# A change to a kernel

A Trainium2 kernel in raw Bass. Each change is traced through the code before it is run; then its result is given, and at the end why.

## The inputs

The reference program's inputs, by name, type and shape:

~~~text
x: float32 [2, 1024, 256]
ctx_1024: float32 [2, 77, 256]
mask_Bx1xSxS2_bk1: bool [2, 1, 1024, 77]
mask_Bx1xSxS2_ik1: int32 [2, 1, 1024, 77]
mask_BxSxS2_ik1: int32 [2, 1024, 77]
mask_BxS2_bf1: bool [2, 77]
L0_xattn_Wq: float32 [256, 256]
L0_xattn_bq: float32 [256]
L0_xattn_Wk: float32 [256, 256]
L0_xattn_bk: float32 [256]
L0_xattn_Wv: float32 [256, 256]
L0_xattn_bv: float32 [256]
L0_xattn_Wo: float32 [256, 256]
L0_xattn_bo: float32 [256]
L0_ffn_gate_w: float32 [8, 256]
L0_ffn_gate_b: float32 [8]
L0_ffn_expert_w: float32 [8, 256, 256]
L0_ffn_expert_b: float32 [8, 256]
L1_xattn_wq: float32 [256, 256]
L1_xattn_wk: float32 [256, 256]
L1_xattn_wv: float32 [256, 256]
L1_xattn_wo: float32 [256, 256]
L1_xattn_bo: float32 [256]
L1_ffn_rhs: float32 [256, 256]
L2_xattn_gamma: float32 [256]
L2_xattn_beta: float32 [256]
L2_ffn_gate_weight: float32 [8, 256]
L2_ffn_e_score_correction_bias: float32 [8]
L2_ffn_gate_proj: float32 [8, 128, 256]
L2_ffn_up_proj: float32 [8, 128, 256]
L2_ffn_down_proj: float32 [8, 256, 128]
L3_xattn_Wq: float32 [256, 1024]
L3_xattn_Wk: float32 [256, 256]
L3_xattn_Wv: float32 [256, 256]
L3_xattn_Wo: float32 [1024, 256]
L3_xattn_rel_pos_bias: float32 [16, 768]
L3_ffn_router_w: float32 [256, 8]
L3_ffn_router_b: float32 [8]
L3_ffn_w1: float32 [8, 256, 1024]
L3_ffn_b1: float32 [8, 1024]
L3_ffn_w2: float32 [8, 1024, 256]
L3_ffn_b2: float32 [8, 256]
L3_ffn_ow1: float32 [256, 1024]
L3_ffn_ob1: float32 [1024]
L3_ffn_ow2: float32 [1024, 256]
L3_ffn_ob2: float32 [256]
~~~

## The kernel

This version passes the check below. Parts that the changes do not touch are left out, as marked.

~~~python
import numpy as np
import concourse.bass as bass
from concourse import mybir
from contextlib import ExitStack
F32 = mybir.dt.float32
F32R = mybir.dt.float32r
BF16 = mybir.dt.bfloat16
I32 = mybir.dt.int32
U8 = mybir.dt.uint8
ALU = mybir.AluOpType
ACT = mybir.ActivationFunctionType
AX = mybir.AxisListType
P = 128
NT = 16
TB = 8
D = 256
CL = 77
HC = 8 * CL
QC = 4 * CL
NEG = -float(2 ** 50)
MAGIC = 12582912.0
NJ = 23
CAP = 320
OVER = 2048 - CAP
NS3 = 8 * CAP + OVER
BLK0 = [0, 1, 3, 4, 6]
BLKN = [2, 3, 2, 3, 2]
C_IDX = 0
C_THR = 8
C_TRI = 16
C_END = 80
C_E320 = 264
C_KIND = 272
C_VIND = 276
C_IDX4 = 531
C_ALL = 535
class Token:
    __slots__ = ("sem", "v", "t")
    def __init__(self):
        self.sem, self.v, self.t = None, None, None
class Steps:
    def __init__(self):
        self.ops, self.held = [], {}
        self.bus = 0.0
    def moved(self, start, n):
        self.bus = max(self.bus, start + 1100.0) + n / 360
        return self.bus + 900.0
class Lane:
    def __init__(self, sem, box):
        self.sem, self.n, self.prog, self.seen, self.box = sem, 0, [], {}, box
        self.t = 0.0
    def wait(self, *toks):
        for k in toks:
            if k is None:
                continue
            if isinstance(k, list):
                self.wait(*k)
                continue
            self.box.held.setdefault(self, []).append(k)
    def put(self, cost, fn, counter=None, late=0.0):
        tok = Token() if counter is not None else None
        self.box.ops.append((self, self.box.held.pop(self, []), cost, fn, counter, tok, late))
        return tok
    def quiet(self, cost, fn):
        self.put(cost, fn)
    def own(self):
        self.n += 1
        return self.sem, self.n, 1
    def do(self, cost, fn, late=120.0):
        return self.put(cost, fn, self.own, late)
    def commit(self, op):
        _, waits, cost, fn, counter, tok, late = op
        start = self.t
        for k in waits:
# ... lines 75 to 85 left out
    def play(self, eng):
        for kind, a, *b in self.prog:
            if kind == 0:
                eng.wait_ge(a, b[0])
            else:
                i = a(eng)
                if b[0] is not None and i is not None:
                    i.then_inc(b[0], b[1])
class Ring:
    def __init__(self, n):
        self.q = [(i, []) for i in range(n)]
    def get(self):
        while not self.q:
            yield
        return self.q.pop(0)
    def free(self, i, *toks):
        self.q.append((i, list(toks)))
    def after(self, *toks):
        self.q = [(i, t + list(toks)) for i, t in self.q]
def bc(ap, dims):
    return bass.AP(tensor=ap.tensor, offset=ap.offset, ap=[list(ap.ap[0])] + [list(d) for d in dims])
def build_model(nc, I, out, last=8):
    ctx = ExitStack()
    with ctx:
        def sb(name, shape, dt=F32):
            return ctx.enter_context(nc.sbuf_tensor("s_" + name, shape, dt))
        def under(name, cols, skip=0):
            with nc.sbuf_tensor("s_" + name + "_skip", [P, skip], F32) if skip else ExitStack():
                with nc.sbuf_tensor("s_" + name, [P, cols], F32R) as t:
                    return t
        def sem(name):
            return ctx.enter_context(nc.semaphore("q_" + name))
        box = Steps()
        PE, AC, DV, PO, SP = (Lane(sem(n), box) for n in ("pe", "act", "dve", "pool", "sp"))
        ps = ctx.enter_context(nc.psum_tensor("ps", [P, 8, 512], F32))
        X = sb("X", [P, NT, D])
        XN = sb("XN", [P, NT, D])
        XNT = sb("XNT", [P, 2, 2, 512])
        KS0 = under("KS0", 2464)
        KQ = sb("KQ", [P, 2464])
        PB = sb("PB", [P, 3, 640])
        PT = sb("PT", [P, 2, 640])
        ATT = sb("ATT", [P, 2, D])
        OT = sb("OT", [P, 2, 2, 128])
# ... lines 130 to 136 left out
        CT = sb("CT", [P, 2, 2, CL])
        CTS = sb("CTS", [P, 2, 2, CL])
        CN = sb("CN", [P, 2, D + 1])
        CST = sb("CST", [P, C_ALL])
        ROPE = sb("ROPE", [P, TB, 2, 64])
        IDN = sb("IDN", [P, P])
        SELF = sb("SELF", [P, 640])
        VAUG = sb("VAUG", [P, 2, 16, 17])
        XS = sb("XS", [P, 2, D])
        XST = sb("XST", [P, 2, 2, 128])
        YB = sb("YB", [P, 3, D])
        GA = sb("GA", [P, 4, D])
        HB = sb("HB", [P, 2, 2, 128])
        HT = sb("HT", [P, 2, 128])
        LG = sb("LG", [P, 2, 8, 8])
        RT = sb("RT", [P, 2, 12, 64])
        RV = sb("RV", [P, 2, 24, 8])
        SLOT = sb("SLOT", [P, 2, 2, 8], I32)
        EIDF = sb("EIDF", [P, 2, 24])
        EID = sb("EID", [P, 2, 24], I32)
        CNT3 = sb("CNT3", [1, 12], I32)
        ST = sb("ST", [P, 4, 24])
        SM = sb("SM", [P, 4, 32])
        SMI = sb("SMI", [P, 4, 4], I32)
        MX = sb("MX", [P, 4, 8])
        REC = sb("REC", [P, 4, 8])
        ONES = sb("ONES", [33, P], F32R)
        BR = sb("BR", [33, 2560], F32R)
        MKR = sb("MKR", [97, 4096], BF16)
        MK = MKR[0:CL, :].rearrange("p (l n) -> p l n", l=2)
        MROW = MKR[96:97, 0:2 * QC].rearrange("p (b n) -> p b n", b=2)
        ZROW = MKR[96:97, 1024:1160]
        SELB = sb("SELB", [CL, QC], BF16)
        UB = sb("UB", [P, P], BF16)
        OB = sb("OB", [P, P], BF16)
        MB = sb("MB", [P, 2, 84], BF16)
        RSQ = sb("RSQ", [P, 2, 256], BF16)
        RSC = sb("RSC", [P, 256])
        LSC = sb("LSC", [P, 2, 4, 4])
        GB = sb("GB", [P, 32])
        GBET = sb("GBET", [P, 2, D])
        QB = sb("QB", [P, 2])
        KB = sb("KB", [P, 4])
        GW = sb("GW", [P, 3, 2, 8])
        B1 = sb("B1", [P, 9, 8])
        xs_d = [nc.dram_tensor(f"xs{b}", [NJ * P, D], F32, kind="Internal").ap() for b in range(2)]
        ys_d = [nc.dram_tensor(f"ys{b}", [NJ * P, D], F32, kind="Internal").ap() for b in range(2)]
        xs3_d = nc.dram_tensor("xs3", [NS3, D], F32, kind="Internal").ap()
        ys3_d = nc.dram_tensor("ys3", [NS3, D], F32, kind="Internal").ap()
        def cst(col, dims, parts=P):
            return bc(CST[0:parts, col:col + 1], dims)
        T = {}
        counts = {}
        dsem = {}
        def arrives(key):
            if key not in dsem:
                dsem[key] = sem("d_" + key)
            def counter():
                counts[key] = counts.get(key, 0) + 16
                return dsem[key], counts[key], 16
            return counter
        def dma(lane, key, o, i, cost=480.0):
            n = 4
            for st, c in o.ap:
                n *= c
            return lane.put(cost, lambda e: e.dma_start(o, i), arrives(key), lambda t: box.moved(t, n))
        some = {}
        def each(key, n, tok):
            some.setdefault(key, []).append(tok)
            if len(some[key]) == n:
                T[key] = some.pop(key)
        def need(*key):
            key = key if len(key) > 1 else key[0]
            while key not in T:
                yield
            return T[key]
        tok = None
        for g in range(4):
            T["x", 0, g] = dma(SP, f"x{g}", X[:, 4 * g:4 * g + 4, :], I["x"][4 * g:4 * g + 4].rearrange("t p d -> p t d"))
            if g == 0:
                dma(SP, "cst", CST[:, :], I["cst"])
                dma(SP, "cst", IDN[:, :], I["idn"])
                dma(SP, "cst", SELF[0:CL, :], I["sel"])
                dma(SP, "cst", CT[:, 0, :, :], I["ctxT"][0].rearrange("(k p) c -> p k c", p=P))
                T["cst"] = dma(SP, "cst", CT[:, 1, :, :], I["ctxT"][1].rearrange("(k p) c -> p k c", p=P))
        W0 = R1[:, 0:2048].rearrange("p (w k n) -> p w k n", w=4, k=2)
        W1 = R1[:, 2048:4096].rearrange("p (w k n) -> p w k n", w=4, k=2)
        KS = [r[:, :].rearrange("p (s g n) -> p s g n", s=2, g=4) for r in (KS0, KS1)]
        VX = [R1[:, 4096 + 1020 * b:5116 + 1020 * b].rearrange("p (h k n) -> p h k n", h=2, k=5) for b in range(2)]
        QS = [r[:, :].rearrange("p (g n) -> p g n", g=4) for r in (QS0, QS1)]
        QT = KQ[:, 0:2048].rearrange("p (a b n) -> p a b n", a=2, b=2)
        WQ3 = R1[:, 0:2048].rearrange("p (k n) -> p k n", k=2)
        VWO = R1[:, 2048:7168].rearrange("p (b h k n) -> p b h k n", b=2, h=2, k=5)
        KBD = R1[:, 7168:8400].rearrange("p (b g n) -> p b g n", b=2, g=4)
        EW = R2[:, 0:4096].rearrange("p (k e n) -> p k e n", k=2, e=8)
        GU = R2[:, 0:4096].rearrange("p (k e n) -> p k e n", k=2, e=8)
        DN = R2[:, 4096:6144].rearrange("p (e n) -> p e n", e=8)
        VTF = R3[:, 0:2560].rearrange("p (o h n) -> p o h n", o=2, h=2)
        RB = R3[:, 0:2464].rearrange("p (s n) -> p s n", s=2)
        WO3 = R4[:, 0:2048].rearrange("p (r n) -> p r n", r=8)
        QRT = R4[:, 0:2048].rearrange("p (s n) -> p s n", s=4)
        WK3 = QT[:, 0, 0, :].rearrange("p (k n) -> p k n", k=2)
        WV3 = QT[:, 0, 1, :].rearrange("p (k n) -> p k n", k=2)
        KR = QT[:, 1, :, :]
        for w, n in enumerate(("L0_Wk", "L0_Wv", "L0_Wq", "L0_Wo")):
            T["w0", w] = dma(SP, f"w0{w}", W0[:, w], I[n].rearrange("(k p) n -> p k n", p=P))
        dma(SP, "vec", QB[:, :], I["bq"])
        dma(SP, "vec", KB[:, :], I["bk"])
        BVR = GA[0:1, 0, :]
        dma(SP, "vec", BVR, I["bv"])
        MKI = YB[0:CL, :, :].rearrange("p s d -> p (s d)").bitcast(I32)[:, 0:512]
        MKU = MKI.bitcast(U8)
        dma(SP, "vec", MKI, I["m0T"])
        RAW = GA[0:1, 1:3, :]
        T["vec"] = dma(SP, "vec", RAW, I["bo01"])
        dma(SP, "cst2", UB_F := XS[:, 0, 0:128], I["umat"])
        dma(SP, "cst2", ROPE[:, :, :, :], I["rope"])
        dma(SP, "cst2", GB[:, 0:8], I["gb0"].partition_broadcast(P))
        dma(SP, "cst2", GB[:, 8:16], I["cb2"].partition_broadcast(P))
        dma(SP, "cst2", GB[:, 16:24], I["rb3"].partition_broadcast(P))
        dma(SP, "cst2", GBET[:, 0, :], I["gamma"].partition_broadcast(P))
        dma(SP, "cst2", GBET[:, 1, :], I["beta"].partition_broadcast(P))
        for k, n in enumerate(("gw0", "gw2", "rw3")):
            dma(SP, "cst2", GW[:, k], I[n].rearrange("(k p) e -> p k e", p=P))
        dma(SP, "cst2", B1[:, :, :], I["b1"])
        dma(SP, "cst2", CN[0:CL, 0, 0:D], I["ctx"][0])
        T["cst2"] = dma(SP, "cst2", CN[0:CL, 1, 0:D], I["ctx"][1])
        sco = Ring(2)
        gen = Ring(4)
        rXNT, rQT, rPB, rPT, rATT, rOT = Ring(2), Ring(2), Ring(3), Ring(2), Ring(2), Ring(2)
        rST, rMX, rREC = Ring(4), Ring(4), Ring(4)
        rXS, rXST, rYB, rHB, rHT = Ring(2), Ring(2), Ring(3), Ring(2), Ring(2)
        def bank(g, cols=512, parts=P, off=0):
            return ps[0:parts, 4 + g, off:off + cols]
        def mm(o, l, r, start, stop, n, dt="f", mark=False, tp=None):
            cost = {"f": max(4 * n / 2.4, 214.0), "r": max(n / 2.4, 107.0), "b": max(n / 2.4, 30.0)}[dt]
            f = lambda e: e.matmul(o, l, r, start=start, stop=stop)
            if mark:
                return PE.do(cost, f, late=230.0)
            PE.quiet(cost, f)
        def tr(o, i, parts=P, mark=False):
            f = lambda e: e.transpose(o, i, IDN[0:parts, 0:parts])
            if mark:
                return PE.do(107.0, f, late=230.0)
            PE.quiet(107.0, f)
        def act(o, i, fn, n, **kw):
            return AC.do(50 + n / 1.2 + 45 * len(kw), lambda e: e.activation(o, i, fn, **kw))
        def tt(o, a, b_, op, n):
            return DV.do(65 + n / 0.96, lambda e: e.tensor_tensor(o, a, b_, op=op))
        def ts(o, a, s1, s2, op0, op1, n):
            cost = 65 + n / 0.96 + (0 if isinstance(s1, float) else 62)
            return DV.do(cost, lambda e: e.tensor_scalar(o, a, s1, s2, op0=op0, op1=op1)) if op1 is not None else \
                DV.do(cost, lambda e: e.tensor_scalar(o, a, s1, None, op0=op0))
        def stt(o, a, s, b_, op0, op1, n):
            return DV.do(65 + n / 0.96 + (0 if isinstance(s, float) else 62), lambda e: e.scalar_tensor_tensor(o, a, s, b_, op0=op0, op1=op1))
        def red(o, a, op, n, negate=False):
            return DV.do(65 + n / 0.96, lambda e: e.tensor_reduce(o, a, axis=AX.X, op=op, negate=negate))
        def vcopy(o, a, n):
            return DV.do(65 + n / 0.96, lambda e: e.tensor_copy(o, a))
        def recip(o, a, n):
            return DV.do(65 + 6.4 * n, lambda e: e.reciprocal(o, a))
        def pts(o, a, s1, s2, op0, op1, n):
            return PO.do(200 + n / 1.2, lambda e: e.tensor_scalar(o, a, s1, s2, op0=op0, op1=op1))
        def ptt(o, a, b_, op, n):
            return PO.do(150 + 2.5 * n / 1.2, lambda e: e.tensor_tensor(o, a, b_, op=op))
        def consts():
            Z = XST[:, :, :, :].rearrange("p a b c -> p (a b c)")
            z = DV.do(300, lambda e: e.memset(Z, 0.0))
            SP.wait(z)
            for k, (d, n) in enumerate(((xs_d[0], NJ * 2 * P), (xs_d[1], NJ * 2 * P), (xs3_d, NS3 * 2))):
                full = n // 2 // P * 2 * P
                T["zero", k] = dma(SP, f"z{k}", d[0:full // 2, :].rearrange("(p r) d -> p (r d)", p=P), bc(Z[:, 0:1], [[0, full // 2 // P], [1, 256]]))
                if full < n:
                    T["zero", k] = dma(SP, f"z{k}", d[full // 2:, :], Z[0:(n - full) // 2, 0:256])
            rXST.after(T["zero", 0], T["zero", 1], T["zero", 2])
            yield
            DV.wait(T["cst"])
            DV.do(100, lambda e: e.memset(PB[:, :, HC:640], 0.0))
            DV.do(100, lambda e: e.memset(CN[0:CL, :, D:D + 1], 1.0))
            DV.do(100, lambda e: e.memset(VAUG[0:CL, :, :, 16:17], 1.0))
            T["sel"] = vcopy(SELB[:, :], SELF[0:CL, 0:QC], QC)
            DV.do(100, lambda e: e.memset(ZROW, 0.0))
            DV.do(100, lambda e: e.memset(MB[:, :, :], 0.0))
            DV.do(100, lambda e: e.memset(OB[:, :], 1.0))
            T["zbr"] = DV.do(100, lambda e: e.memset(BR[:, :].bitcast(F32), 0.0))
            ONF = HB[0:33, 0, 0, :]
            o = DV.do(100, lambda e: e.memset(ONF, 1.0))
            DV.wait(o)
            T["ones"] = o = vcopy(ONES[:, :], ONF, P)
            rHB.after(o)
            yield
            DV.wait(T["vec"])
            T["mk", 0] = ts(MK[:, 0, :], MKU, NEG, None, ALU.mult, None, 2048)
            rYB.after(T["mk", 0])
            h = vcopy(BR[0:1, 2048:2560], RAW, 512)
            DV.wait(h, o)
            T["br", 0] = tt(BR[32:33, 2048:2560], RAW.rearrange("p s d -> p (s d)"), BR[0:1, 2048:2560].bitcast(F32), ALU.subtract, 512)
            yield
            DV.wait(T["cst2"])
            T["cst2b"] = vcopy(UB[:, :], UB_F, P)
            rXS.after(T["cst2b"])
            T["cts"] = ts(CTS[:, :, :, :], CT[:, :, :, :], 1.0 / 16, None, ALU.mult, None, 308)
            yield
        def ln4(src, toks, dst, wfree):
            s, fr = yield from rST.get()
            DV.wait(fr, toks)
            sm = SM[:, s]
            for i in range(4):
                a = DV.do(335, lambda e, i=i: e.bn_stats(ST[:, s, 6 * i:6 * i + 6], src[:, i, :]))
            yield
            DV.wait(a)
            for i in range(4):
                a = DV.do(75, lambda e, i=i: e.bn_aggr(sm[:, 2 * i:2 * i + 2], ST[:, s, 6 * i:6 * i + 6]))
            yield
            mean, var = bc(sm[:, 0:1], [[2, 4]]), bc(sm[:, 1:2], [[2, 4]])
            ve, y, a_, b_, nm, h = (sm[:, 8 + 4 * k:12 + 4 * k] for k in range(6))
            DV.wait(a)
            k = ts(ve, var, 0.0, 1e-5, ALU.max, ALU.add, 4)
            DV.wait(k)
            yield
            w = ts(h, ve, -0.5, None, ALU.mult, None, 4)
            k = ts(SMI[:, s, :], ve.bitcast(I32), 1, None, ALU.logical_shift_right, None, 4)
            DV.wait(k, w)
            yield
            k = ts(y.bitcast(I32), SMI[:, s, :], -1.0, float(0x5F3759DF), ALU.mult, ALU.add, 4)
            DV.wait(k)
            yield
            for _ in range(3):
                k = tt(a_, y, y, ALU.mult, 4)
                DV.wait(k)
                yield
                k = tt(b_, a_, h, ALU.mult, 4)
                DV.wait(k)
                yield
                k = stt(y, b_, 1.5, y, ALU.add, ALU.mult, 4)
                DV.wait(k)
                yield
            k = stt(nm, mean, -1.0, y, ALU.mult, ALU.mult, 4)
            AC.wait(wfree, k)
            yield
            for i in range(4):
                k = act(dst[:, i, :], src[:, i, :], ACT.Identity, 256, scale=y[:, i:i + 1], bias=nm[:, i:i + 1])
            rST.free(s, k)
            yield
            return k
        xfree = {}
        def xn_chunk(b, c, layer):
            t0 = 8 * b + 4 * c
            toks = []
            if layer == 0:
                toks.append((yield from need("x", 0, 2 * b + c)))
            else:
                for t in range(t0, t0 + 4):
                    toks.append((yield from need("x", layer, t)))
            k = yield from ln4(X[:, t0:t0 + 4, :], toks, XN[:, t0:t0 + 4, :], xfree.get((b, c), []))
            T["xn", layer, b, c] = k
            return k
# ... lines 394 to 409 left out
            return s, done, pt
        WA = [W0, W1]
        def kv01(l, b):
            yield from need("sel")
            w = WA[l]
            old, oldv = [], []
            if l == 1:
                for c in range(2):
                    old += yield from need("qdone", 0, b, c)
                oldv = yield from need("pvdone", 0, b)
            e, ef = yield from rPB.get()
            g, gf = yield from gen.get()
            PE.wait(gf, T["cst"], (yield from need(f"w{l}", 0)))
            for q in range(4):
                for k in range(2):
# ... lines 425 to 427 left out
            if l == 0:
                DV.wait(p, ef, T["vec"])
                a = tt(rest.rearrange("p (g c) -> p g c", g=4), bank(g, QC).rearrange("p (g c) -> p g c", g=4), bc(KB[:, 0:1], [[1, 4], [0, CL]]), ALU.add, QC)
                gen.free(g, a)
# ... lines 432 to 441 left out
            yield
            DV.wait(a, T["cst"], old)
            for j, part in enumerate((held, rest.bitcast(F32R))):
                a = tt(KS[b][:, j].rearrange("p g (i c) -> p g i c", c=CL), bc(part[:, 0:1], [[CL, 4], [0, 4], [1, CL]]), cst(C_KIND, [[0, 4], [1, 4], [0, CL]]), ALU.mult, 4 * QC)
            rPB.free(e, a)
            T["kx", l, b] = a
            yield
            g, gf = yield from gen.get()
            PE.wait(gf, (yield from need(f"w{l}", 1)), T["vec"], (yield from need("ones")))
            for k in range(2):
                p = mm(bank(g, D, CL), CT[:, b, k, :], w[:, 1, k, :], k == 0, k == 1 and l == 1, D, mark=k == 1)
            if l == 0:
                p = mm(bank(g, D, CL), ONES[0:1, 0:CL].bitcast(F32), BVR, False, True, D, mark=True)
            AC.wait(p, T.get(("va", b)), T["sel"])
            a = act(VAUG[0:CL, b, :, 0:16], bank(g, D, CL).rearrange("p (h d) -> p h d", h=16), ACT.Copy, D)
            gen.free(g, a)
            yield
            for h in range(2):
                g, gf = yield from gen.get()
                PE.wait(gf, a)
                for j in range(5):
                    n = 17 * BLKN[j]
                    h0 = 8 * h + BLK0[j]
                    r = VAUG[0:CL, b, h0:h0 + BLKN[j], :].rearrange("p h d -> p (h d)")
                    p = mm(bank(g, n, off=51 * j), SELF[0:CL, 128 * j:128 * j + 128], r, True, True, n, mark=j == 4)
                for j in range(5):
# ... lines 468 to 474 left out
        def lnq01(l, b, c):
# ... lines 476 to 481 left out
            for h in range(2):
# ... lines 483 to 487 left out
                for j in range(2):
                    own = slice(64 * j, 64 * j + 64)
                    o, i = QS[q][own, 2 * h + j, :], ps[own, 4 + g, :]
                    if l == 0:
                        AC.wait(T["vec"])
                        a = act(o, i, ACT.Identity, 512, bias=QB[own, h:h + 1])
                    else:
# ... lines 495 to 509 left out
        def softmax(sl, mask):
# ... lines 511 to 524 left out
            return e, a
        def turn(e, tok):
            u, uf = yield from rPT.get()
            g, gf = yield from gen.get()
            PE.wait(gf, tok)
            for j in range(4):
                p = tr(bank(g, 128, off=128 * j), PB[:, e, 128 * j:128 * j + 128], mark=j == 3)
            AC.wait(uf, p)
            a1 = act(PT[:, u, 0:512], bank(g), ACT.Copy, 512)
            gen.free(g, a1)
            yield
            g, gf = yield from gen.get()
            PE.wait(gf)
            p = tr(bank(g, 128), PB[:, e, 512:640], mark=True)
            rPB.free(e, p)
            DV.wait(uf, p)
            a2 = vcopy(PT[:, u, 512:640], bank(g, 128), 128)
            gen.free(g, a2)
            yield
            return u, [a1, a2]
        LEAD = 7
        def att01(l, t, h):
# ... lines 547 to 560 left out
            sl, sf = yield from sco.get()
            PE.wait(sf, T["sel"], mk, qa, kx)
            for j in range(2):
                mm(ps[:, 2 * sl + j, 0:QC], MK[:, l, 128 * t:128 * t + 128], SELB[:, :], True, False, QC, "b")
# ... lines 565 to 569 left out
            yield
            e, tok = yield from softmax(sl, p)
            u, toks = yield from turn(e, tok)
            vx = yield from need("vx", l, b, h)
            g, gf = yield from gen.get()
            PE.wait(gf, toks, vx, T["cst2b"])
            mm(bank(g, 136), OB[96:97, :], ZROW, True, False, 136, "b")
            for j in range(5):
                n = 17 * BLKN[j]
# ... lines 579 to 592 left out
        def tail01(l, t):
# ... lines 594 to 607 left out
            w = WA[l]
            PE.wait(gf, a, (yield from need(f"w{l}", 3)), T["br", 0])
            for k in range(2):
                mm(bank(g, D), OT[:, u, k, :], w[:, 3, k, :], k == 0, False, D)
# ... lines 612 to 619 left out
            yield
        def first_max(v, oh, tmp, m, n, idx, tok, g=8):
            DV.wait(tok)
            a = red(m, v, ALU.max, g * n)
            DV.wait(a)
# ... lines 625 to 638 left out
        def RV_SCR(m, g):
            return bass.AP(tensor=m.tensor, offset=m.offset + 8, ap=[list(m.ap[0]), [1, g]])
        def r8(b, k):
            return RT[:, b, k, :].rearrange("p (t e) -> p t e", e=8)
        def logits(b, layer, wi, bias):
            outs = []
            for c in range(2):
                k = yield from xn_chunk(b, c, layer)
                s, done, pt = yield from xn_turn(b, c, k)
                g, gf = yield from gen.get()
                PE.wait(gf, done, T["cst2"])
                for i in range(4):
                    for k in range(2):
                        p = mm(bank(g, 8, off=8 * i), XNT[:, s, k, 128 * i:128 * i + 128], GW[:, wi, k, :], k == 0, k == 1, 8, mark=i + k == 4)
                rXNT.free(s, p)
                xfree[b, c] = pt
                DV.wait(p, T.get(("lgfree", b)), T["cst2"])
                o = LG[:, b, 4 * c:4 * c + 4, :]
                src = bank(g, 32).rearrange("p (t e) -> p t e", e=8)
# ... lines 658 to 663 left out
                yield
            return outs
        def dispatch(b, layer, oh1, oh2, tok):
            DV.wait(tok, T.get(("mbfree", b)))
            a = tt(MB[:, b, 0:64], RT[:, b, oh1, :], RT[:, b, oh2, :], ALU.add, 64)
            yield
            g, gf = yield from gen.get()
            PE.wait(gf, a, T["cst2b"])
            mm(bank(g, 72), UB[:, :], MB[:, b, 0:72], True, False, 72, "b")
            for t in range(8):
                n = 8 - t
                p = mm(bank(g, 8 * n, off=8 * (t + 1)).rearrange("p (t e) -> p t e", e=8), OB[:, :], bc(MB[:, b, 8 * t:8 * t + 1], [[0, n], [1, 8]]), False, t == 7, 8 * n, "b", mark=t == 7)
            T["mbfree", b] = p
            yield
# ... lines 678 to 718 left out
            yield
            PO.wait(sl, T["zero", b], T.get(("xsfree", b)), T["xn", layer, b, 0], T["xn", layer, b, 1])
            sc = []
            for t in range(8):
# ... lines 723 to 728 left out
        def XST_E(b):
            return RT[0:1, b, 2:5, :].rearrange("p k n -> p (k n)")[:, 0:8 * NJ].rearrange("p (j e) -> p j e", e=8)
        def scatter(b, dst, src, idx):
            return PO.put(1040, lambda e: e.indirect_dma_start(out=dst[:, :], out_offset=bass.IndirectOffsetOnAxis(ap=idx, axis=0), in_=src, in_offset=None), arrives(f"sc{b}"), 2400)
        def gather(key, src, dst, idx):
            return PO.put(1040, lambda e: e.indirect_dma_start(out=dst, out_offset=None, in_=src[:, :], in_offset=bass.IndirectOffsetOnAxis(ap=idx, axis=0)), arrives(key), 2400)
# ... lines 735 to 813 left out
        def expert(layer, b, j):
# ... lines 815 to 836 left out
            if layer == 1:
                PE.wait(gf, a, eid, (yield from need("ew")), (yield from need("br", 1)))
                PE.quiet(100, lambda e: load_eid(e, b, j))
                for k in range(2):
# ... lines 841 to 895 left out
        EWF = R2[:, :]
        def load_eid(e, b, j):
            if "r" not in regs:
                regs["r"] = e.alloc_register("eidr")
            i = e.reg_load(regs["r"], EID[0:1, b, j:j + 1])
            regs["v"] = e.snap(regs["r"], min_val=0, max_val=7)
            return i
        def combine(layer, b, t):
# ... lines 904 to 908 left out
            s, sf = yield from rGA.get()
            PO.wait(sf, ys)
            for k in range(2):
                gs.append((2 * s + k, gather(f"ga{s}{k}", ys_d[b], GA[:, 2 * s + k, :], SLOT[:, b, k, t:t + 1])))
# ... lines 913 to 926 left out
        def rhs_quant():
            raw = XS3R
            d = dma(SP, "rhs", raw, I["rhsT"].rearrange("(k p) n -> p k n", p=P))
            am, sc, rs = (LSC[:, 1, k, 0:2] for k in range(3))
            DV.wait(d)
            a = DV.do(600, lambda e: e.tensor_reduce(am, raw, axis=AX.X, op=ALU.max, apply_absolute_value=True))
            DV.wait(a)
            a = ts(sc, am, 1e-12, float(np.float32(1.0) / np.float32(127.0)), ALU.max, ALU.mult, 2)
            DV.wait(a)
            a = recip(rs, sc, 2)
            DV.wait(a)
            yield
            for h in range(2):
                a = ts(raw[:, h, :], raw[:, h, :], rs[:, h:h + 1], 127.0, ALU.mult, ALU.min, 256)
            DV.wait(a)
            a = ts(raw, raw, -127.0, MAGIC, ALU.max, ALU.add, 512)
            DV.wait(a)
            a = ts(raw, raw, -MAGIC, None, ALU.add, None, 512)
            yield
            for k in range(2):
                g, gf = yield from gen.get()
                PE.wait(gf, a, T["cst"])
                for h in range(2):
                    p = tr(bank(g, 128, off=128 * h), raw[:, h, 128 * k:128 * k + 128], mark=h == 1)
                AC.wait(p)
                c = act(RSQ[:, k, :], bank(g, 256), ACT.Copy, 256)
                gen.free(g, c)
                yield
            DV.wait(p, a)
            for h in range(2):
                a = ts(raw[:, h, 0:128], IDN[:, :], sc[:, h:h + 1], None, ALU.mult, None, 128)
            g, gf = yield from gen.get()
            onf = raw[:, 0, 128:256]
            b_ = DV.do(100, lambda e: e.memset(onf, 1.0))
            PE.wait(gf, a, b_)
            for h in range(2):
                p = mm(bank(g, 128, off=128 * h), onf, raw[:, h, 0:128], True, True, 128, mark=h == 1)
            AC.wait(p)
            T["rhs"] = [act(RSC[:, :], bank(g, 256), ACT.Copy, 256), c]
            gen.free(g, T["rhs"][0])
            T["rawfree"] = p
            yield
        XS3R = R2[:, 4096:4608].rearrange("p (k n) -> p k n", k=2)
        QTB = sb("QTB", [P, 2, 2, 128], BF16)
# ... lines 971 to 1029 left out
        def att2(b, c):
# ... lines 1031 to 1036 left out
            g, gf = yield from gen.get()
            PE.wait(gf, done, mk, T["sel"], T["cts"])
            for i in range(4):
                mm(bank(g, CL, off=CL * i), MK[:, 0, 128 * (t0 + i):128 * (t0 + i) + 128], SELB[:, 0:CL], True, False, CL, "b")
# ... lines 1041 to 1063 left out
            O = XN[:, t0:t0 + 4, :]
            r, rf = yield from rREC.get()
            for i in range(4):
                g, gf = yield from gen.get()
                PE.wait(gf, a, T["sel"], T["cst2"])
                p = mm(bank(g, D + 1), PT[0:CL, u, 128 * i:128 * i + 128], CN[0:CL, b, :], True, True, D + 1, mark=True)
                DV.wait(p, rf, pt)
                v = recip(REC[:, r, i:i + 1], bank(g, 1, off=D), 1)
# ... lines 1072 to 1077 left out
            for i in range(4):
                PO.wait(T["xn", 4, b, c], T["cst2"])
                z = ptt(X[:, t0 + i, :], X[:, t0 + i, :], GBET[:, 1, :], ALU.add, 256)
            k = yield from ln4(O, [v], O, [])
# ... lines 1082 to 1193 left out
        def ln3(b, c):
            k = yield from xn_chunk(b, c, 6)
            s, done, pt = yield from xn_turn(b, c, k)
            xfree[b, c] = pt
            T["q3", b, c] = (s, done)
            T["q3use", b, c] = []
        def att3(t, h):
# ... lines 1201 to 1230 left out
            yield
            PO.wait(a)
            a = ptt(QT[:, u, 0, :], QT[:, u, 0, :], QT[:, u, 1, :], ALU.add, 512)
            yield
# ... lines 1235 to 1280 left out
            g, gf = yield from gen.get()
            PE.wait(gf, toks, T["vwo", b])
            for j in range(5):
                p = mm(bank(g, D), PT[:, u, 128 * j:128 * j + 128], VWO[:, b, h, j, :], j == 0, j == 4, D, mark=j == 4)
# ... lines 1285 to 1297 left out
        def route3(b):
# ... lines 1299 to 1361 left out
            yield
            PO.wait(sl, T["zero", 2], T["xn", 7, b, 0], T["xn", 7, b, 1])
            for t in range(8):
                sc = scatter(b, xs3_d, XN[:, 8 * b + t, :], SLOT[:, b, 0, t:t + 1])
# ... lines 1366 to 1371 left out
        FW = [R2[:, 0:4096], R1[:, 0:4096], R1[:, 4096:8192], XN[:, :, :].rearrange("p t d -> p (t d)")]
# ... lines 1373 to 1377 left out
        def weights3(e):
# ... lines 1379 to 1393 left out
            raw = SELF[0:1, 256 * q:256 * q + 256]
            SP.wait(fr, qf, T["va", 0], T["va", 1])
            d = dma(SP, f"b2{q}", raw, I["b2"][:, 256 * e:256 * e + 256])
            w1 = FW[s][:, 0:2048].rearrange("p (k n) -> p k n", k=2)
# ... lines 1398 to 1420 left out
            def load(e):
                for i in range(9):
                    creg["n", i] = e.alloc_register(f"n{i}")
                    last = e.reg_load(creg["n", i], CNT3[0:1, i:i + 1])
                for c in range(0, OVER, 128):
                    creg["c", c] = e.alloc_register(f"c{c}")
                    e.reg_mov(creg["c", c], c)
                return last
            T["creg"] = PE.do(4000, load)
            yield
        def when(x, c, cost, o, *fns):
            def both(e):
                with e.If_lt(creg["c", c], creg["n", x]):
                    for f in fns:
                        i = f(e)
                    i.then_inc(PE.sem, 1)
                with e.Else():
                    e.matmul(o, OB[:, 0:o.shape[0]], Z3[:, 0:o.shape[-1]], start=True, stop=True).then_inc(PE.sem, 1)
            return PE.put(cost, both, PE.own, 230.0)
        def ffn3(x, c, r0, n):
# ... lines 1441 to 1494 left out
        def final3(t):
# ... lines 1496 to 1498 left out
            s, sf = yield from rGA.get()
            PO.wait(sf, ys)
            d = gather(f"ga{s}0", ys3_d, GA[:, 2 * s, :], SLOT[:, t // 8, 0, t % 8:t % 8 + 1])
            yield
# ... lines 1503 to 1507 left out
        def store(t):
            a = yield from need("x", last, t)
            SP.wait(a)
            T["out", t] = dma(SP, "out", out[t], X[:, t, :])
            yield
        def loads():
            for w, n in enumerate(("L1_wk", "L1_wv", "L1_wq", "L1_wo")):
                T["w1", w] = dma(SP, f"w1{w}", W1[:, w], I[n].rearrange("(k p) n -> p k n", p=P))
            T["ew"] = dma(SP, "ew", EW, I["ew"].rearrange("(k p) e n -> p k e n", p=P))
            yield
            d = dma(PO, "m1", MK[:, 1, :], I["m1T"], cost=1040)
            raw = R2[0:1, 4096:6144]
            d0 = dma(SP, "eb", raw, I["eb"])
            yield
            DV.wait(d0, T["zbr"])
            h = vcopy(BR[0:1, 0:2048], raw, 2048)
            DV.wait(h)
            yield
            T["br", 1] = tt(BR[32:33, 0:2048], raw, BR[0:1, 0:2048].bitcast(F32), ALU.subtract, 2048)
            yield
            DV.wait(d)
            T["mk", 1] = ts(MK[:, 1, :], MK[:, 1, :], 0.0, NEG, ALU.is_equal, ALU.mult, 1024)
            yield
            yield from rhs_quant_after()
        def rhs_quant_after():
            SP.wait(T["br", 1])
            yield from rhs_quant()
        def loads2():
            use = []
            for b in range(2):
                for c in range(2):
                    use += yield from need("qdone", 0, b, c)
            PO.wait(use)
            d = dma(PO, "m2", MK[:, 0, :], I["m2T"], cost=1040)
            DV.wait(d)
            yield
            T["mk", 2] = ts(MK[:, 0, :], MK[:, 0, :], 0.0, NEG, ALU.is_equal, ALU.mult, 1024)
            yield
        def loads3():
            use = []
            for b in range(2):
                use.append((yield from need("ewuse", b)))
            SP.wait(use, T["rawfree"])
            dma(SP, "gu", GU, I["gu"].rearrange("(k p) e n -> p k e n", p=P))
            T["gu"] = dma(SP, "gu", DN, I["dn"].rearrange("e p n -> p e n"))
            yield
        def prep3_after():
            yield from need("rhs")
            SP.wait((yield from need("mk", 2)))
            yield from prep3()
        def stream(b):
# ... lines 1559 to 1588 left out
            if last >= 8:
                out_.append((0, route3(b)))
            return out_
        def joint():
            out_ = [consts(), loads()]
            if last >= 5:
                out_.append(loads2())
            if last >= 6:
                out_.append(loads3())
            if last >= 7:
                out_.append(prep3_after())
            if last >= 8:
                out_ += [weights3(e) for e in (0, 1, 2, 8, 3, 4, 5, 6, 7)]
            return out_
        def ends():
            out_ = []
            if last >= 8:
                out_ += [counts3()] + [ffn3(*c) for c in chunks3]
                out_ += [final3(t) for t in range(NT)]
            return out_ + [store(t) for t in range(NT)]
        def take(ops):
            for op in ops:
                op[0].commit(op)
        def begin(op):
            t = op[0].t
            for k in op[1]:
                if k.v is None:
                    return None
                t = max(t, k.t)
            return t
# ... lines 1619 to 1664 left out
            def _(e):
                SP.play(e)
            @block.gpsimd
            def _(e):
                PO.play(e)
            @block.scalar
            def _(e):
                AC.play(e)
            @block.vector
            def _(e):
                DV.play(e)
            @block.tensor
            def _(e):
                PE.play(e)
_OUTS = [((2, 1024, 256), 'float32')]
def _layout(A):
    f32 = np.float32
    L = {}
    a = {k: np.asarray(v) for k, v in A.items()}
    L["x"] = a["x"].reshape(NT, P, D)
    ctx = a["ctx_1024"]
# ... lines 1686 to 1696 left out
    L["bk"] = np.tile(a["L0_xattn_bk"].reshape(4, 64).T, (2, 1))
# ... lines 1698 to 1742 left out
def kernel(**inputs):
    import concourse.bacc as _bacc
    from concourse.bass_utils import run_bass_kernel_spmd as _run
    nc = _bacc.Bacc("TRN2", target_bir_lowering=False, num_devices=1)
    L = _layout(inputs)
    arrays = {f"in_{k}_dram": v for k, v in L.items()}
    I = {k: nc.dram_tensor(f"in_{k}_dram", v.shape, mybir.dt.from_np(v.dtype), kind="ExternalInput").ap() for k, v in L.items()}
    o = nc.dram_tensor("out_0_dram", (NT, P, D), F32, kind="ExternalOutput").ap()
    build_model(nc, I, o)
    r = _run(nc, [arrays], core_ids=[0])
    return r.results[0]["out_0_dram"].reshape(2, 1024, D)
~~~

## The check

Each version is built for the chip and then run in the instruction-level simulator with its race detector on. The run must end, and the outputs must be finite and agree with the reference within bounds. A version can fail by a data race, a semaphore race, a deadlock, NaN or inf, wrong values, a read of memory that it has not written, or a refusal by the build. The simulator fills memory that was never written with NaN and refuses most reads of bytes that still belong to an earlier tile. The race detector takes semaphore waits and drains, with what follows from them, as order. Queue order serves between TensorE's matmuls and transposes, except in the row-tile case below; on another engine it does not order a compute instruction's write after an earlier compute instruction's read, whatever the distance. It also counts as data races, when nothing orders them, two engines on one PSUM bank and 32-partition quadrant, reads included; two matmuls from different row tiles of one tiling mode into one bank and quadrant; and two Pool instructions in which different Q7 cores both read or both write the same 16 partitions, the cores being counted from each operand's start partition. A wait on an engine's compute instruction covers its earlier compute instructions. Most reads of SBUF or PSUM bytes last written under another tensor's name are refused, padding included.

## Change 1, to the kernel above

~~~diff
--- before.py
+++ after.py
@@ -210,15 +210,6 @@
             while key not in T:
                 yield
             return T[key]
-        tok = None
-        for g in range(4):
-            T["x", 0, g] = dma(SP, f"x{g}", X[:, 4 * g:4 * g + 4, :], I["x"][4 * g:4 * g + 4].rearrange("t p d -> p t d"))
-            if g == 0:
-                dma(SP, "cst", CST[:, :], I["cst"])
-                dma(SP, "cst", IDN[:, :], I["idn"])
-                dma(SP, "cst", SELF[0:CL, :], I["sel"])
-                dma(SP, "cst", CT[:, 0, :, :], I["ctxT"][0].rearrange("(k p) c -> p k c", p=P))
-                T["cst"] = dma(SP, "cst", CT[:, 1, :, :], I["ctxT"][1].rearrange("(k p) c -> p k c", p=P))
         W0 = R1[:, 0:2048].rearrange("p (w k n) -> p w k n", w=4, k=2)
         W1 = R1[:, 2048:4096].rearrange("p (w k n) -> p w k n", w=4, k=2)
         KS = [r[:, :].rearrange("p (s g n) -> p s g n", s=2, g=4) for r in (KS0, KS1)]
@@ -238,19 +229,34 @@
         WK3 = QT[:, 0, 0, :].rearrange("p (k n) -> p k n", k=2)
         WV3 = QT[:, 0, 1, :].rearrange("p (k n) -> p k n", k=2)
         KR = QT[:, 1, :, :]
-        for w, n in enumerate(("L0_Wk", "L0_Wv", "L0_Wq", "L0_Wo")):
-            T["w0", w] = dma(SP, f"w0{w}", W0[:, w], I[n].rearrange("(k p) n -> p k n", p=P))
-        dma(SP, "vec", QB[:, :], I["bq"])
-        dma(SP, "vec", KB[:, :], I["bk"])
         BVR = GA[0:1, 0, :]
-        dma(SP, "vec", BVR, I["bv"])
         MKI = YB[0:CL, :, :].rearrange("p s d -> p (s d)").bitcast(I32)[:, 0:512]
         MKU = MKI.bitcast(U8)
-        dma(SP, "vec", MKI, I["m0T"])
         RAW = GA[0:1, 1:3, :]
-        T["vec"] = dma(SP, "vec", RAW, I["bo01"])
-        dma(SP, "cst2", UB_F := XS[:, 0, 0:128], I["umat"])
-        dma(SP, "cst2", ROPE[:, :, :, :], I["rope"])
+        UB_F = XS[:, 0, 0:128]
+        def load_x(g):
+            T["x", 0, g] = dma(SP, f"x{g}", X[:, 4 * g:4 * g + 4, :], I["x"][4 * g:4 * g + 4].rearrange("t p d -> p t d"))
+        def load_w0(w, n):
+            T["w0", w] = dma(SP, f"w0{w}", W0[:, w], I[n].rearrange("(k p) n -> p k n", p=P))
+        load_x(0)
+        dma(SP, "cst", CST[:, :], I["cst"])
+        dma(SP, "cst", IDN[:, :], I["idn"])
+        for b in range(2):
+            T["cst"] = dma(SP, "cst", CT[:, b, :, :], I["ctxT"][b].rearrange("(k p) c -> p k c", p=P))
+        load_w0(0, "L0_Wk")
+        dma(SP, "vec", QB[:, :], I["bq"])
+        T["vec"] = dma(SP, "vec", KB[:, :], I["bk"])
+        load_w0(2, "L0_Wq")
+        dma(SP, "sel", SELF[0:CL, :], I["sel"])
+        dma(SP, "sel", MKI, I["m0T"])
+        T["self"] = dma(SP, "sel", BVR, I["bv"])
+        load_w0(1, "L0_Wv")
+        load_x(1)
+        dma(SP, "bo", RAW, I["bo01"])
+        T["bo"] = dma(SP, "bo", UB_F, I["umat"])
+        load_w0(3, "L0_Wo")
+        load_x(2)
+        load_x(3)
         dma(SP, "cst2", GB[:, 0:8], I["gb0"].partition_broadcast(P))
         dma(SP, "cst2", GB[:, 8:16], I["cb2"].partition_broadcast(P))
         dma(SP, "cst2", GB[:, 16:24], I["rb3"].partition_broadcast(P))
@@ -258,9 +264,10 @@
         dma(SP, "cst2", GBET[:, 1, :], I["beta"].partition_broadcast(P))
         for k, n in enumerate(("gw0", "gw2", "rw3")):
             dma(SP, "cst2", GW[:, k], I[n].rearrange("(k p) e -> p k e", p=P))
+        dma(SP, "cst2", CN[0:CL, 0, 0:D], I["ctx"][0])
+        dma(SP, "cst2", CN[0:CL, 1, 0:D], I["ctx"][1])
         dma(SP, "cst2", B1[:, :, :], I["b1"])
-        dma(SP, "cst2", CN[0:CL, 0, 0:D], I["ctx"][0])
-        T["cst2"] = dma(SP, "cst2", CN[0:CL, 1, 0:D], I["ctx"][1])
+        T["cst2"] = dma(SP, "cst2", ROPE[:, :, :, :], I["rope"])
         sco = Ring(2)
         gen = Ring(4)
         rXNT, rQT, rPB, rPT, rATT, rOT = Ring(2), Ring(2), Ring(3), Ring(2), Ring(2), Ring(2)
@@ -299,43 +306,44 @@
             return PO.do(200 + n / 1.2, lambda e: e.tensor_scalar(o, a, s1, s2, op0=op0, op1=op1))
         def ptt(o, a, b_, op, n):
             return PO.do(150 + 2.5 * n / 1.2, lambda e: e.tensor_tensor(o, a, b_, op=op))
+        ZSRC = XST[:, :, :, :].rearrange("p a b c -> p (a b c)")
+        ONF = HB[0:33, 0, 0, :]
         def consts():
-            Z = XST[:, :, :, :].rearrange("p a b c -> p (a b c)")
-            z = DV.do(300, lambda e: e.memset(Z, 0.0))
-            SP.wait(z)
+            fills = [(ONF, 1.0), (VAUG[0:CL, :, :, 16:17], 1.0), (PB[:, :, HC:640], 0.0), (OB[:, :], 1.0), (ZROW, 0.0),
+                     (CN[0:CL, :, D:D + 1], 1.0), (MB[:, :, :], 0.0), (BR[:, :].bitcast(F32), 0.0), (ZSRC, 0.0)]
+            for k, (o, v) in enumerate(fills):
+                f = PO.do(2200 if k == 7 else 200, lambda e, o=o, v=v: e.memset(o, v))
+                PO.wait(f)
+                T["fill" if k < 5 else "fill2"] = f
+            rPB.after(T["fill"])
+            yield
+            DV.wait(T["fill"])
+            T["ones"] = vcopy(ONES[:, :], ONF, P)
+            rHB.after(T["ones"])
+            yield
+            DV.wait(T["self"])
+            T["sel"] = vcopy(SELB[:, :], SELF[0:CL, 0:QC], QC)
+            yield
+            T["mk", 0] = ts(MK[:, 0, :], MKU, NEG, None, ALU.mult, None, 2048)
+            rYB.after(T["mk", 0])
+            yield
+            DV.wait(T["bo"], T["fill2"])
+            h = vcopy(BR[0:1, 2048:2560], RAW, 512)
+            DV.wait(h)
+            T["br", 0] = tt(BR[32:33, 2048:2560], RAW.rearrange("p s d -> p (s d)"), BR[0:1, 2048:2560].bitcast(F32), ALU.subtract, 512)
+            yield
+            T["ub"] = vcopy(UB[:, :], UB_F, P)
+            rXS.after(T["ub"])
+            yield
+        def zeros():
+            yield from need("kx", 0, 1)
+            SP.wait(T["fill2"])
             for k, (d, n) in enumerate(((xs_d[0], NJ * 2 * P), (xs_d[1], NJ * 2 * P), (xs3_d, NS3 * 2))):
                 full = n // 2 // P * 2 * P
-                T["zero", k] = dma(SP, f"z{k}", d[0:full // 2, :].rearrange("(p r) d -> p (r d)", p=P), bc(Z[:, 0:1], [[0, full // 2 // P], [1, 256]]))
+                T["zero", k] = dma(SP, f"z{k}", d[0:full // 2, :].rearrange("(p r) d -> p (r d)", p=P), bc(ZSRC[:, 0:1], [[0, full // 2 // P], [1, 256]]))
                 if full < n:
-                    T["zero", k] = dma(SP, f"z{k}", d[full // 2:, :], Z[0:(n - full) // 2, 0:256])
+                    T["zero", k] = dma(SP, f"z{k}", d[full // 2:, :], ZSRC[0:(n - full) // 2, 0:256])
             rXST.after(T["zero", 0], T["zero", 1], T["zero", 2])
-            yield
-            DV.wait(T["cst"])
-            DV.do(100, lambda e: e.memset(PB[:, :, HC:640], 0.0))
-            DV.do(100, lambda e: e.memset(CN[0:CL, :, D:D + 1], 1.0))
-            DV.do(100, lambda e: e.memset(VAUG[0:CL, :, :, 16:17], 1.0))
-            T["sel"] = vcopy(SELB[:, :], SELF[0:CL, 0:QC], QC)
-            DV.do(100, lambda e: e.memset(ZROW, 0.0))
-            DV.do(100, lambda e: e.memset(MB[:, :, :], 0.0))
-            DV.do(100, lambda e: e.memset(OB[:, :], 1.0))
-            T["zbr"] = DV.do(100, lambda e: e.memset(BR[:, :].bitcast(F32), 0.0))
-            ONF = HB[0:33, 0, 0, :]
-            o = DV.do(100, lambda e: e.memset(ONF, 1.0))
-            DV.wait(o)
-            T["ones"] = o = vcopy(ONES[:, :], ONF, P)
-            rHB.after(o)
-            yield
-            DV.wait(T["vec"])
-            T["mk", 0] = ts(MK[:, 0, :], MKU, NEG, None, ALU.mult, None, 2048)
-            rYB.after(T["mk", 0])
-            h = vcopy(BR[0:1, 2048:2560], RAW, 512)
-            DV.wait(h, o)
-            T["br", 0] = tt(BR[32:33, 2048:2560], RAW.rearrange("p s d -> p (s d)"), BR[0:1, 2048:2560].bitcast(F32), ALU.subtract, 512)
-            yield
-            DV.wait(T["cst2"])
-            T["cst2b"] = vcopy(UB[:, :], UB_F, P)
-            rXS.after(T["cst2b"])
-            T["cts"] = ts(CTS[:, :, :, :], CT[:, :, :, :], 1.0 / 16, None, ALU.mult, None, 308)
             yield
         def ln4(src, toks, dst, wfree):
             s, fr = yield from rST.get()
@@ -410,8 +418,8 @@
             return s, done, pt
         WA = [W0, W1]
         def kv01(l, b):
-            yield from need("sel")
             w = WA[l]
+            yield from need("fill")
             old, oldv = [], []
             if l == 1:
                 for c in range(2):
@@ -447,18 +455,18 @@
             T["kx", l, b] = a
             yield
             g, gf = yield from gen.get()
-            PE.wait(gf, (yield from need(f"w{l}", 1)), T["vec"], (yield from need("ones")))
+            PE.wait(gf, (yield from need(f"w{l}", 1)), T["self"], (yield from need("ones")))
             for k in range(2):
                 p = mm(bank(g, D, CL), CT[:, b, k, :], w[:, 1, k, :], k == 0, k == 1 and l == 1, D, mark=k == 1)
             if l == 0:
                 p = mm(bank(g, D, CL), ONES[0:1, 0:CL].bitcast(F32), BVR, False, True, D, mark=True)
-            AC.wait(p, T.get(("va", b)), T["sel"])
+            AC.wait(p, T.get(("va", b)), T["fill"])
             a = act(VAUG[0:CL, b, :, 0:16], bank(g, D, CL).rearrange("p (h d) -> p h d", h=16), ACT.Copy, D)
             gen.free(g, a)
             yield
             for h in range(2):
                 g, gf = yield from gen.get()
-                PE.wait(gf, a)
+                PE.wait(gf, a, T["self"])
                 for j in range(5):
                     n = 17 * BLKN[j]
                     h0 = 8 * h + BLK0[j]
@@ -572,7 +580,7 @@
             u, toks = yield from turn(e, tok)
             vx = yield from need("vx", l, b, h)
             g, gf = yield from gen.get()
-            PE.wait(gf, toks, vx, T["cst2b"])
+            PE.wait(gf, toks, vx, T["fill"])
             mm(bank(g, 136), OB[96:97, :], ZROW, True, False, 136, "b")
             for j in range(5):
                 n = 17 * BLKN[j]
@@ -664,11 +672,11 @@
                 yield
             return outs
         def dispatch(b, layer, oh1, oh2, tok):
-            DV.wait(tok, T.get(("mbfree", b)))
+            DV.wait(tok, T.get(("mbfree", b)), T["fill2"])
             a = tt(MB[:, b, 0:64], RT[:, b, oh1, :], RT[:, b, oh2, :], ALU.add, 64)
             yield
             g, gf = yield from gen.get()
-            PE.wait(gf, a, T["cst2b"])
+            PE.wait(gf, a, T["ub"])
             mm(bank(g, 72), UB[:, :], MB[:, b, 0:72], True, False, 72, "b")
             for t in range(8):
                 n = 8 - t
@@ -1065,7 +1073,7 @@
             r, rf = yield from rREC.get()
             for i in range(4):
                 g, gf = yield from gen.get()
-                PE.wait(gf, a, T["sel"], T["cst2"])
+                PE.wait(gf, a, T["fill2"], T["cst2"])
                 p = mm(bank(g, D + 1), PT[0:CL, u, 128 * i:128 * i + 128], CN[0:CL, b, :], True, True, D + 1, mark=True)
                 DV.wait(p, rf, pt)
                 v = recip(REC[:, r, i:i + 1], bank(g, 1, off=D), 1)
@@ -1511,6 +1519,8 @@
             T["out", t] = dma(SP, "out", out[t], X[:, t, :])
             yield
         def loads():
+            yield from need("zero", 1)
+            T["cts"] = ts(CTS[:, :, :, :], CT[:, :, :, :], 1.0 / 16, None, ALU.mult, None, 308)
             for w, n in enumerate(("L1_wk", "L1_wv", "L1_wq", "L1_wo")):
                 T["w1", w] = dma(SP, f"w1{w}", W1[:, w], I[n].rearrange("(k p) n -> p k n", p=P))
             T["ew"] = dma(SP, "ew", EW, I["ew"].rearrange("(k p) e n -> p k e n", p=P))
@@ -1519,7 +1529,7 @@
             raw = R2[0:1, 4096:6144]
             d0 = dma(SP, "eb", raw, I["eb"])
             yield
-            DV.wait(d0, T["zbr"])
+            DV.wait(d0, T["fill2"])
             h = vcopy(BR[0:1, 0:2048], raw, 2048)
             DV.wait(h)
             yield
@@ -1531,6 +1541,7 @@
             yield from rhs_quant_after()
         def rhs_quant_after():
             SP.wait(T["br", 1])
+            yield from need("x", 1, 7)
             yield from rhs_quant()
         def loads2():
             use = []
@@ -1590,7 +1601,7 @@
                 out_.append((0, route3(b)))
             return out_
         def joint():
-            out_ = [consts(), loads()]
+            out_ = [consts(), zeros(), loads()]
             if last >= 5:
                 out_.append(loads2())
             if last >= 6:
~~~

### Trace

1. Hunks in order.
 - Load block moved: the x, cst, w0 and vec loads leave their place; `W0` and the views are now built first.
 - New SP order through `load_x` and `load_w0`. `vec` shrinks to QB and KB. New keys: `sel` (SELF, MKI, BVR) and `bo` (RAW, UB_F).
 - `cst2` reordered, ending with ROPE.
 - `consts`: nine Pool memsets with tokens `fill` and `fill2`, followed by DVE copies. The zeroing of xs_d and xs3_d moves to `zeros`.
 - Waits changed in `kv01`, `att01`, `dispatch`, `att2` and `loads`.
 - CTS moves to `loads`. `rhs_quant_after` gains `need("x", 1, 7)`. `joint` gains `zeros()`.

2. Load counts. `cst` has CST, IDN, CT0 and CT1, so T["cst"] holds 64, the full total. `vec` has two loads (32), `sel` three (48), `bo` two (32). Each token is the last of its key, so no wait meets a partial sum. UB_F is XS[:,0,0:128], RAW is GA[0:1,1:3], BVR is GA[0:1,0] and MKI lies in YB; these are disjoint and named as before.

3. Fills. k runs 0 to 8, and each memset is followed by `PO.wait(f)`, which attaches to the next Pool op, so ONF (partitions 0-32), ZROW (start partition 96) and the rest are ordered between Q7 cores. `o=o, v=v` binds each value. T["fill"] ends at k=4 (ZROW) and covers ONF, VAUG column 16, PB tails and OB. T["fill2"] ends at k=8 and covers CN, MB, BR and ZSRC. The wait left after k=8 is harmless. All targets are SBUF, which GpSimd may write; BR is written through a float32 view as before.

4. Does each reader of a filled buffer wait?
 - ONES copy: `DV.wait(T["fill"])`.
 - PB: `rPB.after(T["fill"])` runs in the same step, and `kv01` takes its PB slot after `need("fill")`.
 - VAUG: AC waits T["fill"], and PE waits on AC's `a`.
 - OB and ZROW in `att01`: T["fill"].
 - BR row 0: the DVE copies wait T["fill2"] in both `consts` and `loads`; PE reaches it through `br`.
 - MB: `dispatch` waits fill2 before its DVE write, and PE waits on that write.
 - CN column D: `att2` waits fill2; columns 0:D come with cst2. The bytes are disjoint.

5. Which readers lost T["vec"] or T["sel"]? BVR is read by PE after T["self"]. SELF as the stationary operand: `PE.wait(gf, a, T["self"])`. The SELB copy waits self. MKU is read on DVE after that wait in the same generator. RAW waits bo. UB is copied after the bo wait, and `dispatch` waits T["ub"]. QB and KB are still under vec.

6. Was the removed `DV.wait(T["cst"])` covering something? `kv01` builds KS with an explicit T["cst"], and its first PE group waits T["cst"] before reading CT. The lines of `xn_turn`, which reads IDN, are left out and unchanged. The removed `DV.wait(T["cst2"])`: `logits` still waits cst2 on PE and DVE, and `att2` waits it on PE and Pool. The `ffn3` read of B1 lies behind the logits of its layer.

7. CTS now has no wait of its own. `loads` first needs ("zero",1), which needs ("kx",0,1). That key is set after the earlier step of `kv01(0,1)`, whose DVE add waited on `p`, a matmul behind T["cst"]. If that step is committed before the generator advances, as the `yield` structure suggests, the CT read is ordered through PE. The committing code is partly left out. `att2` waits T["cts"], much later.

8. Zero loads: xs has n = 5888 and full = 5888; xs3 has n = 8576 and full = 8448, leaving 128, so 64 rows. Both sources are inside ZSRC, and SP waits fill2. Could a scatter miss T["zero", b]? It needs layer-0 attention to be traced, which comes after kx of both batches in normal priority. `rXST.after` runs in the same step as the loads. An expert taking an XST slot earlier would escape it, but experts read xs_d, which is produced by scatters; their opening lines are left out.

9. Does `SP.wait(T["br", 1])` survive `yield from need("x", 1, 7)`? The held wait attaches to the next SP put of its own generator. The rhs load writes R2[:,4096:4608], while the DVE `br` ops read R2[0:1,4096:6144]. So the wait lands on the rhs load. No printed line breaks it. `weights3` is partly hidden, but its slot 0 is R2, in use by EW.

10. Does the delay of rhs cause a cycle? ("x",1,7) depends on layer-0 attention, which uses w0, mk 0 and br 0, none from rhs. `loads` depends on zeros, and zeros on kx (0,1). w1, ew and mk 1 are reached by `need` where printed. T["rawfree"] is read directly in `loads3`, but only after ewuse of layer 1, later than rhs. No cycle.

11. SELF is overwritten in `weights3` after waits on T["va", 0] and T["va", 1]. Previously the AC write of VAUG had waited T["sel"], ordering the SELB copy's read. Now it waits only fill. Is the read of SELF still ordered? By layer 3 the va tokens should be layer 1's, behind pvdone and the `att01` matmuls that waited T["sel"] on PE. The line that sets va is left out, but any engine behind those matmuls inherits the order.

12. Direct lookups: T["sel"] in `att01` comes with mk 0, which is set later than sel. T["br", 0] in `tail01` and T["ub"] in `dispatch` are one or two `consts` steps on, ahead of a whole attention tile. Uses of the dropped names cst2b and zbr are replaced wherever printed.

13. Weighing. Every moved read has a producer wait. The riskiest new access is the rhs load into R2 after the held `SP.wait(T["br", 1])`. Next is the SELF overwrite, ordered through the layer-0 matmuls that wait T["sel"]. The forecast is a pass, with leftover risk in hidden lines and in the held wait.

Verdict before the run: it passes the check (chance of passing: 79 in 100).

### Result

The version passed the check.

## Why change 1 passed

A near version failed with a data race:

~~~text
RaceCondition: Serialization hazard (Pool instruction with Q7 core 6 writing SBUF partitions 96-111 then Pool instruction with Q7 core 0 writing SBUF partitions 96-111): the earlier instruction is Pool instruction #8 and engine Pool is only synchronized with Pool instructions through #4 when the current instruction issues; two Q7 cores both reading, or both writing, the same 16 SBUF partitions at the same time can corrupt data and hang the Pool engine (seen on trn2 hardware). Make the Pool engine wait for the earlier instruction's completion before it issues the current one.
Earlier instruction:
[cut]
~~~

From that version to this one:

~~~diff
--- before.py
+++ after.py
@@ -310,13 +310,10 @@
         ONF = HB[0:33, 0, 0, :]
         def consts():
-            PO.do(200, lambda e: e.memset(VAUG[0:CL, :, :, 16:17], 1.0))
-            PO.do(100, lambda e: e.memset(ONF, 1.0))
-            PO.do(300, lambda e: e.memset(PB[:, :, HC:640], 0.0))
-            PO.do(200, lambda e: e.memset(OB[:, :], 1.0))
-            T["fill"] = PO.do(100, lambda e: e.memset(ZROW, 0.0))
-            PO.do(100, lambda e: e.memset(CN[0:CL, :, D:D + 1], 1.0))
-            PO.do(200, lambda e: e.memset(MB[:, :, :], 0.0))
-            PO.do(2200, lambda e: e.memset(BR[:, :].bitcast(F32), 0.0))
-            T["fill2"] = PO.do(900, lambda e: e.memset(ZSRC, 0.0))
+            fills = [(ONF, 1.0), (VAUG[0:CL, :, :, 16:17], 1.0), (PB[:, :, HC:640], 0.0), (OB[:, :], 1.0), (ZROW, 0.0),
+                     (CN[0:CL, :, D:D + 1], 1.0), (MB[:, :, :], 0.0), (BR[:, :].bitcast(F32), 0.0), (ZSRC, 0.0)]
+            for k, (o, v) in enumerate(fills):
+                f = PO.do(2200 if k == 7 else 200, lambda e, o=o, v=v: e.memset(o, v))
+                PO.wait(f)
+                T["fill" if k < 5 else "fill2"] = f
             rPB.after(T["fill"])
             yield
~~~

The likeliest place to break was the move of the memsets from `DV` to Pool. The message states the rule: two Q7 cores that both write the same 16 partitions need a completion wait between the two Pool instructions. Cores are counted from each operand's start partition.

`OB[:, :]` starts at partition 0, so core 6 writes 96-111. `ZROW` is `MKR[96:97, 1024:1160]`, so core 0 serves its partition 96. The two tensors are different, yet the partition group is the same.

The near version issued `OB` and then `ZROW` with no wait. Likely `OB` is Pool instruction #8. If the four memsets VAUG, ONF, PB and OB are #5 to #8, this also fits "only synchronized with Pool instructions through #4". The message does not name the tensors.

In this version `PO.wait(f)` after each `PO.do` attaches to the next Pool instruction, so the `ZROW` memset waits for `OB`, and a wait covers the earlier instructions too. It also orders `ZROW` before `MB[:, :, :]`, the same clash in reverse. The skill's GPSIMD page agrees that consecutive Pool instructions are not a barrier between cores.

The readers on other engines are held by `T["fill"]` and `T["fill2"]`, the tokens of the fifth and ninth memsets. The simulator pass settles nothing about the chip; a chip run is not run.

The trace in hindsight. The forecast was right. Step 3 decided it: it put `ZROW` at start partition 96 and saw that `PO.wait(f)` orders the memsets between Q7 cores. It did not work out the core 6 and core 0 pair, and step 13 ranked the rhs load as riskiest instead. 

The recount agrees: 64, 32, 48 and 32 for the load tokens, and 5888, 8576, 8448 and 64 rows for the zero loads.

Steps 6, 7, 8, 9, 10 and 11 rested partly on left-out lines (B1's reader, the committing code, the start of `expert`, `weights3`, the layer of `ewuse`, the setting of va). The pass shows that none of these doubts makes the checker fail this build.

To carry over. When memsets or other compute move from the Vector engine to Pool, compare the start partitions of all Pool operands, even of unrelated tensors. Where different Q7 cores write one 16-partition group, check that the later instruction waits for the earlier one's completion.
